# A change to a kernel

A Trainium2 kernel in Tile. Each change is traced through the code before it is run; then its result is given, and at the end why.

## The inputs

From the reference program:

~~~python
kernel_name = 'mk_adj_ffn_d2_adj_256_08e486'
~~~

The reference program's inputs, by name, type and shape:

~~~text
x: float32 [4096, 256]
adj: int32 [4096, 4096]
L0_gnn_W: float32 [4, 256, 64]
L0_gnn_a1: float32 [4, 64]
L0_gnn_a2: float32 [4, 64]
L0_ffn_ln_w: float32 [256]
L0_ffn_ln_b: float32 [256]
L0_ffn_W: float32 [256, 256]
L0_ffn_b: float32 [256]
L1_gnn_t: float32 []
L1_gnn_W1: float32 [4, 256, 64]
L1_gnn_a1: float32 [4, 128]
L1_gnn_W2: float32 [4, 256, 64]
L1_gnn_a2: float32 [4, 128]
L1_ffn_router_w1: float32 [256, 128]
L1_ffn_router_b1: float32 [128]
L1_ffn_router_w2: float32 [128, 6]
L1_ffn_router_b2: float32 [6]
L1_ffn_expert_w1: float32 [6, 256, 256]
L1_ffn_expert_b1: float32 [6, 256]
L1_ffn_expert_w2: float32 [6, 256, 256]
L1_ffn_expert_b2: float32 [6, 256]
L1_ffn_expert_w3: float32 [6, 256, 256]
L1_ffn_expert_b3: float32 [6, 256]
~~~

## The kernel

This version passes the check below. Parts that the changes do not touch are left out, as marked.

~~~python
import functools
import math
from contextlib import ExitStack
import concourse.bass as bass
import concourse.tile as tile
from concourse import mybir
from concourse.masks import make_identity
from concourse._compat import with_exitstack
F32 = mybir.dt.float32
BF16 = mybir.dt.bfloat16
F16 = mybir.dt.float16
I32 = mybir.dt.int32
I8 = mybir.dt.int8
F8 = mybir.dt.float8e4
AF = mybir.ActivationFunctionType
OP = mybir.AluOpType
AX = mybir.AxisListType
PSUM = bass.MemoryType.PSUM
DRAM = bass.MemoryType.DRAM
P = 128
C = 256
KC = C // P
H = 4
D = C // H
E = 6
G = 4
EPS = 1e-5
LEAK = 0.2
ONE8 = float(0x38)
FFN_STEPS = 30
DV = D + 1
SCALE = 2.0**-4
LOW = 2.0**11
TINY = 1e-30
def bcast_rows(ap, n=P):
    return bass.AP(tensor=ap.tensor, offset=ap.offset, ap=[[0, n]] + [list(x) for x in ap.ap])
@with_exitstack
def gnn_ffn_kernel(ctx: ExitStack, tc: tile.TileContext, a: dict, out: bass.AP):
    nc = tc.nc
    x, adj = a["x"], a["adj"]
    N = x.shape[0]
    NT = N // P
    NG = NT // G
    GR = G * P
    NJ = NT // 2
    TR = 2 * P
    NJC = NT // 8
    const = ctx.enter_context(tc.tile_pool(name="const", bufs=1))
    keep = ctx.enter_context(tc.tile_pool(name="keep", bufs=1))
    stream = ctx.enter_context(tc.tile_pool(name="stream", bufs=4))
    dram = ctx.enter_context(tc.tile_pool(name="dram", bufs=1, space=DRAM))
    ident = const.tile([P, P], F32, name="ident")
    make_identity(nc, ident)
    mone = const.tile([P, 1], F32, name="mone")
    nc.gpsimd.memset(mone, -1.0)
    ones = const.tile([2 * H, P], F32, name="ones")
    nc.gpsimd.memset(ones, 1.0)
    lnscale = const.tile([P, 1], F32, name="lnscale")
    nc.gpsimd.memset(lnscale, math.log(SCALE * LOW))
    mhalf = const.tile([P, G], F32, name="mhalf")
    nc.gpsimd.memset(mhalf, -0.5)
    edges = dram.tile([NJC, G, P, 4, 8, TR], F8, name="edges")
    fd = dram.tile([2 * H, N], F32, name="fd")
    x1d = dram.tile([N, C], F32, name="x1d")
    x2d = dram.tile([N, C], F32, name="x2d")
    h1d = dram.tile([N, C], F32, name="h1d")
    x3d = dram.tile([N, C], F32, name="x3d")
    def rows_of(t, g):
        return t[g * GR : (g + 1) * GR, :].rearrange("(r p) c -> p r c", p=P)
    ahead = {}
    def rows_in():
        return stream.tile([P, G * C], F32, name="rows")
    def load_ahead(src, g, view=rows_of):
        t = rows_in().rearrange("p (r c) -> p r c", c=C)
        nc.sync.dma_start(t, view(src, g))
        ahead[g] = t
    def over_std(pool, src):
        st = pool.tile([P, G, 6], F32, name="ln_st")
        mv = pool.tile([P, G, 2], F32, name="ln_mv")
        for r in range(G):
            nc.vector.bn_stats(st[:, r, :], src[:, r, :])
        for r in range(G):
            nc.vector.bn_aggr(mv[:, r, :], st[:, r, :])
        rstd = pool.tile([P, G], F32, name="ln_rstd")
        nc.vector.tensor_scalar(rstd, mv[:, :, 1], EPS, None, op0=OP.add)
        nc.gpsimd.tensor_tensor(rstd, rstd, mhalf, OP.pow)
        return rstd, mv
    def transposed(psum, src, name="tp"):
        ps = psum.tile([P, KC, GR], F32, name=name)
        for k in range(KC):
            for r in range(G):
                nc.tensor.transpose(ps[:, k, r * P : (r + 1) * P], src[:, r, k * P : (k + 1) * P], ident)
        return ps
    mean = const.tile([P, P], F32, name="mean")
    nc.gpsimd.memset(mean, 1.0 / C)
    def weights(tag, W, a_src, a_dst, norm):
        w = keep.tile([P, KC, C + 2 * H], F32, name=f"{tag}_w")
        def load(pool):
            for k in range(KC):
                nc.scalar.dma_start(
                    w[:, k, :C].rearrange("p (h o) -> p h o", h=H),
                    W[:, k * P : (k + 1) * P, :].rearrange("h p o -> p h o"),
                )
            ab = pool.tile([P, 2, H, D], F32, name=f"{tag}_ab")
            nc.scalar.dma_start(ab[:, 0], bcast_rows(a_src))
            nc.scalar.dma_start(ab[:, 1], bcast_rows(a_dst))
            return ab
        def make(pool, small_ps, ab):
            prod = pool.tile([P, 2, H, D], F32, name="prod")
            for k in range(KC):
                wk = w[:, k, :C].rearrange("p (h o) -> p h o", h=H)
                for s in range(2):
                    nc.vector.tensor_tensor(prod[:, s], wk, ab[:, s], OP.mult)
                nc.vector.tensor_reduce(
                    w[:, k, C:].rearrange("p (s h) -> p s h", s=2), prod, axis=AX.X, op=OP.add
                )
            if norm:
                pt = small_ps()[:, : C + 2 * H]
                for k in range(KC):
                    nc.tensor.matmul(pt, mean, w[:, k, :], start=(k == 0), stop=(k == KC - 1))
                for k in range(KC):
                    nc.vector.tensor_tensor(w[:, k, :], w[:, k, :], pt, OP.subtract)
        return w, (load, make)
    def attention(tag, src, norm, w, others, chunks, first, ends, following):
        starts = [sum(chunks[:c]) for c in range(len(chunks))]
        CM = max(chunks)
        with ExitStack() as scope:
            lay = scope.enter_context(tc.tile_pool(name=f"{tag}_lay", bufs=1))
            vals = lay.tile([P, NT, H, 2, 2, DV], F16, name="vals")
            r = lay.tile([P, NT, H], F32, name="r")
            nf2 = lay.tile([P, NT, H], F32, name="nf2")
            hs = lay.tile([P, 1, H, DV], F32, name="hs")
            mask = scope.enter_context(tc.tile_pool(name=f"{tag}_mask", bufs=4))
            fpool = scope.enter_context(tc.tile_pool(name=f"{tag}_f", bufs=2))
            end = None if first else scope.enter_context(tc.tile_pool(name=f"{tag}_end", bufs=1))
            masks, f1b = {}, {}
            pieces = scope.enter_context(tc.tile_pool(name=f"{tag}_pieces", bufs=2)) if first else None
            def load_f1(c, h):
                n0, w = starts[c] * P, chunks[c] * P
                f1b[c, h] = fpool.tile([P, CM * P], F32, name="f1b")
                nc.sync.dma_start(f1b[c, h][:, :w], bcast_rows(fd[h, n0 : n0 + w]))
            def load_mask(c, g):
                m = masks[c, g] = mask.tile([P, 4, 8, TR], F8, name="m")
                nc.sync.dma_start(m, edges[c, g])
            arow, prow = {}, {}
            def load_piece(c, n):
                g, part = n // 4, n % 4
                i0 = c * CM * P + part * TR
                arow[n] = pieces.tile([P, 2, 8 * P], I32, name="rows_a", bufs=3)
                nc.sync.dma_start(
                    arow[n],
                    adj[i0 : i0 + TR, g * 8 * P : (g + 1) * 8 * P].rearrange("(p s) n -> p s n", s=2),
                )
            def to_bytes(n):
                prow[n] = pieces.tile([P, 8 * P, 2], I8, name="rows_p", bufs=2)
                nc.vector.tensor_scalar(
                    prow[n].rearrange("p n s -> p s n"), arow.pop(n), 0, ONE8, op0=OP.is_gt, op1=OP.mult
                )
            def turn(dst, n):
                nc.sync.dma_start_transpose(
                    dst.rearrange("p j n -> p (j n)").bitcast(BF16).rearrange("p (j n) -> p j n", j=8),
                    prow.pop(n).rearrange("p n s -> p (n s)").bitcast(BF16),
                )
            def first_masks(n):
                g, part = n // 4, n % 4
                if part == 0:
                    masks[0, g] = mask.tile([P, 4, 8, TR], F8, name="m")
                to_bytes(n)
                turn(masks[0, g][:, part], n)
                if part == 3:
                    nc.sync.dma_start(edges[0, g], masks[0, g])
            with ExitStack() as ps:
                prep = ps.enter_context(tc.tile_pool(name=f"{tag}_prep", bufs=1))
                work = ps.enter_context(tc.tile_pool(name=f"{tag}_pw", bufs=2))
                ps_h = ps.enter_context(tc.tile_pool(name=f"{tag}_pph", bufs=1, space=PSUM))
                ps_s = ps.enter_context(tc.tile_pool(name=f"{tag}_pps", bufs=1, space=PSUM))
                ps_m = ps.enter_context(tc.tile_pool(name=f"{tag}_ppm", bufs=1, space=PSUM))
                sums = ps_m.tile([P, C], F32, name="sums") if norm else None
                ps_t = ps.enter_context(tc.tile_pool(name=f"{tag}_ppt", bufs=1, space=PSUM))
                xs = None if norm else prep.tile([P, KC, NG], F32, name="xs")
                fs = prep.tile([P, NT, 2 * H], F32, name="fs")
                mb = prep.tile([P, 1, H], F32, name="mb")
                rows, xTs, halves, stds = {}, {}, {}, {}
                def small_ps():
                    return ps_s.tile([P, 512], F32, name="sp")
                def load(g):
                    if g in ahead:
                        rows[g] = ahead.pop(g)
                    else:
                        load_ahead(src, g)
                        rows[g] = ahead.pop(g)
                def columns(g):
# ... lines 193 to 196 left out
                    xT = xTs[g] = work.tile([P, KC, GR], F32, name="xT")
                    if norm:
                        nc.scalar.copy(xT, pt)
                    else:
                        for k in range(KC):
                            nc.scalar.activation(
                                xT[:, k, :], pt[:, k, :], AF.Identity, accum_out=xs[:, k, g : g + 1]
                            )
                def greatest():
                    fm = prep.tile([P, 2 * H], F32, name="fm")
                    nc.vector.tensor_reduce(fm, fs[:, :G, :].rearrange("p t s -> p s t"), axis=AX.X, op=OP.max)
                    pt = small_ps()
                    nc.tensor.transpose(pt[: 2 * H, :P], fm, ident)
                    fx = prep.tile([2 * H, 1], F32, name="fx")
                    nc.vector.tensor_reduce(fx, pt[: 2 * H, :P], axis=AX.X, op=OP.max)
                    dm = prep.tile([2 * H, 2 * H], F32, name="dm")
                    nc.vector.tensor_scalar(dm, ident[: 2 * H, : 2 * H], fx, None, op0=OP.mult)
                    pt = small_ps()
                    nc.tensor.matmul(pt[:, : 2 * H], ones, dm, start=True, stop=True)
                    nc.vector.tensor_copy(mb[:, 0, :], pt[:, H : 2 * H])
                def products(g):
                    xT = xTs.pop(g)
                    phs = []
                    for i in range(G):
                        if i % 2 == 0:
                            phs.append(ps_h.tile([P, 2, 512], F32, name=f"ph{i // 2}"))
# ... lines 223 to 231 left out
                    hc = work.tile([P, G, C], F32, name="hc", bufs=1)
                    for i, ph in enumerate(phs):
                        t = g * G + 2 * i
                        f = ph[:, :, C : C + 2 * H]
                        if norm:
# ... lines 237 to 239 left out
                            )
                        else:
                            nc.vector.tensor_copy(fs[:, t : t + 2, :], f)
                        nc.scalar.copy(hc[:, 2 * i : 2 * i + 2, :], ph[:, :, :C])
                    if g == 0:
                        greatest()
                    gm = work.tile([P, G, H], F32, name="gm")
                    nc.vector.tensor_tensor(gm, fs[:, at, H:], mb.to_broadcast([P, G, H]), OP.subtract)
                    bd = work.tile([P, 2, G, H], F32, name="bd")
                    for part in range(2):
                        nc.scalar.activation(bd[:, part], gm, AF.Exp, bias=lnscale, scale=LEAK if part else 1.0)
                    pt = small_ps()
                    nc.tensor.transpose(
                        pt[: G * 2 * H, :P], fs[:, at, :].rearrange("p t s -> p (t s)"), ident
                    )
                    rows.pop(g)
                    if sums is not None:
                        for i in range(G):
                            nc.tensor.matmul(
                                sums,
                                stds[g][:, i : i + 1].to_broadcast([P, P]),
                                hc[:, i, :],
                                start=(g == 0 and i == 0),
                                stop=(g == NG - 1 and i == G - 1),
                            )
                    rt = work.tile([G * 2 * H, P], F32, name="rt")
# ... lines 266 to 268 left out
                    )
                    if (g + 1) * G == -(-chunks[0] // G) * G:
                        load_f1(0, 0)
                    b = bd
                    if norm:
                        b = work.tile([P, 2, G, H], F32, name="b")
                        nc.gpsimd.tensor_tensor(
                            b, bd, stds.pop(g)[:, None, :, None].to_broadcast([P, 2, G, H]), OP.mult
                        )
                    nc.gpsimd.tensor_scalar(nf2[:, at, :], fs[:, at, H:], -1.0, None, op0=OP.mult)
                    return hc, bd, b
                def upper(g, hc, bd, b):
                    at = slice(g * G, (g + 1) * G)
                    vs = []
                    for part in range(2):
                        v = halves[g, part] = work.tile([P, G, H, DV], F32, name="v", bufs=4)
                        nc.gpsimd.tensor_copy(v[:, :, :, D : D + 1], bd[:, part, :, :, None])
                        vs.append(v)
                    for part in range(2):
                        nc.vector.tensor_tensor(
                            vs[part][:, :, :, :D],
                            hc.rearrange("p i (h o) -> p i h o", h=H),
                            b[:, part, :, :, None].to_broadcast([P, G, H, D]),
                            OP.mult,
                        )
                    for part in range(2):
                        nc.scalar.activation(vals[:, at, :, part, 0, :], vs[part], AF.Copy, scale=1.0 / LOW)
                def lower(g):
                    at = slice(g * G, (g + 1) * G)
                    for part in range(2):
                        nc.vector.scalar_tensor_tensor(
                            vals[:, at, :, part, 1, :].rearrange("p t h c -> p (t h) c"),
                            vals[:, at, :, part, 0, :].rearrange("p t h c -> p (t h) c"),
                            -LOW,
                            halves.pop((g, part)).rearrange("p t h c -> p (t h) c"),
                            op0=OP.mult,
                            op1=OP.add,
                        )
                if first:
                    load_piece(0, 0)
                load(0)
                load(1)
                if first:
                    for n in (1, 2):
                        load_piece(0, n)
                if not first:
                    load_mask(0, 0)
                late = [functools.partial(make, prep, small_ps, get(prep)) for get, make in others]
                for g in range(NG + 2):
# ... lines 318 to 325 left out
                    if g < 2:
                        columns(g)
                    if g == 0 and late:
                        late.pop(0)()
                    if 1 <= g <= NG:
                        upper(g - 1, *now)
                    if first:
                        for n in range(2 * g, min(2 * g + 2, 16)):
                            first_masks(n)
                            if n + 3 < 16:
                                load_piece(0, n + 3)
                    elif g in (2, 4, 6):
                        load_mask(0, g // 2)
                    if g in (3, 5) and late:
                        late.pop(0)()
                nc.vector.tensor_tensor(r, fs[:, :, :H], mb.to_broadcast([P, NT, H]), OP.add)
                nc.scalar.activation(r, r, AF.Exp, scale=1.0 - LEAK)
                pt = sums
                if sums is None:
                    xt = prep.tile([P, KC], F32, name="xt")
                    nc.vector.tensor_reduce(xt, xs, axis=AX.X, op=OP.add)
                    xsb = prep.tile([P, KC, P], F32, name="xsb")
                    nc.gpsimd.tensor_copy(xsb, xt[:, :, None].to_broadcast([P, KC, P]))
                    pt = small_ps()
                    for k in range(KC):
                        nc.tensor.matmul(pt[:, :C], xsb[:, k, :], w[:, k, :C], start=(k == 0), stop=(k == KC - 1))
                nc.scalar.activation(
                    hs[:, 0, :, :D], pt[:, :C].rearrange("p (h o) -> p h o", h=H), AF.Copy, scale=TINY
                )
                nc.gpsimd.memset(hs[:, 0, :, D : D + 1], TINY * N)
            if first:
                end = scope.enter_context(tc.tile_pool(name=f"{tag}_end", bufs=1))
            work = scope.enter_context(tc.tile_pool(name=f"{tag}_work", bufs=2))
            ps_o = scope.enter_context(tc.tile_pool(name=f"{tag}_pso", bufs=1, space=PSUM))
            units = [(c, h, q) for c in range(len(chunks)) for h in range(H) for q in range(NJ)]
            steps, accs = {}, {}
            def step_of(at, s):
                if at >= len(units):
                    return
                c, h, q = units[at]
                if s == 0:
                    steps[at] = work.tile([P, 4, 2, TR], I8, name="st", bufs=4)
                out, f1, f2 = steps[at][:, :, s], f1b[c, h].rearrange("p (b n) -> p b n", n=TR), nf2[:, 2 * q + s, h : h + 1]
                if s == 1 and at % (6 if first and c + 1 < len(chunks) else 3) == 2:
                    nc.vector.tensor_scalar(out, f1, f2, -1.0, op0=OP.is_gt, op1=OP.mult)
                else:
                    nc.scalar.activation(out, f1, AF.Sign, bias=f2, scale=-1.0)
            def split(acc, n):
                return acc[:, :n, : 4 * DV].rearrange("p i (b s c) -> p i b s c", b=2, s=2)
            def lower_sums(i0, n, acc):
                lo = end.tile([P, 4, 2, DV], F32, name="lo", bufs=2)
                nc.scalar.activation(lo[:, :n], split(acc, n)[:, :, :, 1, :], AF.Copy, scale=1.0 / LOW)
                return lo
            def whole_sums(u, lo, i0, n, acc):
                nc.vector.tensor_tensor(
                    u[:, i0 : i0 + n], split(acc, n)[:, :, :, 0, :], lo[:, :n], OP.add
                )
            def close(c, h, u):
                nt, t0 = chunks[c], starts[c]
                begin, finish = ends
                more = begin(t0, nt, h, end)
                v = u[:, :, 0, :]
                nc.vector.tensor_tensor(
                    v[:, :nt], v[:, :nt], r[:, t0 : t0 + nt, h : h + 1].to_broadcast([P, nt, DV]), OP.mult
                )
                yield
                nc.vector.tensor_tensor(v[:, :nt], v[:, :nt], u[:, :nt, 1, :], OP.add)
                yield
                nc.vector.tensor_tensor(v[:, :nt], v[:, :nt], hs[:, :, h, :].to_broadcast([P, nt, DV]), OP.add)
                z = end.tile([P, CM, 1], F32, name="z", bufs=2)
                nc.vector.reciprocal(z[:, :nt], v[:, :nt, D : D + 1])
                yield
                o = v[:, :, :D]
                nc.vector.tensor_tensor(o[:, :nt], v[:, :nt, :D], z[:, :nt].to_broadcast([P, nt, D]), OP.mult)
                yield
                e = end.tile([P, CM, D], F32, name="e")
                nc.scalar.activation(e[:, :nt], o[:, :nt], AF.Exp)
                yield
                finish(t0, nt, h, o[:, :nt], e[:, :nt], more)
                yield
            todo = []
            def make(c):
                load_piece(c, 0)
                load_piece(c, 1)
                for n in range(16):
                    if n + 2 < 16:
                        load_piece(c, n + 2)
                    to_bytes(n)
                    yield
                    t = pieces.tile([P, 8, TR], F8, name="turned", bufs=3)
                    turn(t, n)
                    yield
                    yield
                    nc.sync.dma_start(edges[c, n // 4, :, n % 4], t)
                    yield
            LEAD, LAG = 2, 2
            pairs = {}
            def products(at, k):
                c, h, q = units[at]
                masked = pairs[at]
                for s in range(2):
                    j = 2 * q + s
                    v = vals[:, j, h].rearrange("p b s c -> p (b s c)")
                    i0, n, acc = accs[c, h][k]
                    for i in range(n):
                        at_i = (i0 + i) * P
                        rows = slice(at_i % TR, at_i % TR + P)
                        for part in range(2):
                            cols = slice(2 * part * DV, 2 * (part + 1) * DV)
                            nc.tensor.matmul(
                                acc[:, i, cols],
                                masked[part][:, at_i // TR, s, rows],
                                v[:, cols],
                                start=(j == 0 and part == 0),
                                stop=(j == NT - 1 and part == 1),
                                skip_group_check=True,
                            )
            def space(c, h, k):
                nt = chunks[c]
                n0 = 4 if nt > 6 else nt // 2
                i0, n = ((0, n0), (n0, nt - n0))[k]
                accs.setdefault((c, h), []).append(
                    (i0, n, ps_o.tile([P, (4, CM - 4)[k], 512], F32, name=f"acc{k}"))
                )
            closing, making = None, None
            with tc.manual_schedule(engines={mybir.EngineType.DVE, mybir.EngineType.Activation}):
                for at in range(LEAD):
                    for s in range(2):
                        step_of(at, s)
                for at in range(len(units) + LAG):
                    b = at - LAG
                    bc, bh, bq = units[b] if b >= 0 else (0, 0, -1)
                    before = units[b - 1][:2] if b > 0 and bq == 0 else None
                    if before:
                        u = end.tile([P, CM, 2, DV], F32, name="u")
                    if at < len(units):
                        c, h, q = units[at]
                        if q == 0 and h == 0 and first and c + 1 < len(chunks):
                            making = make(c + 1)
                        if q == 4 and at + NJ < len(units):
                            load_f1(*units[at + NJ - 4][:2])
                    los = []
                    for k in range(2):
                        if before:
                            los.append(lower_sums(*accs[before][k]))
                        step_of(at + LEAD, k)
                    if before:
                        whole_sums(u, los[0], *accs[before][0])
                    if at < len(units):
                        pairs[at] = [work.tile([P, 4, 2, TR], F8, name=f"m{part}", bufs=4) for part in range(2)]
                        whole, step, above, below = (
                            t.bitcast(I32).rearrange("p b s n -> p b (s n)")
                            for t in (
                                masks[c, q // 4][:, :, 2 * (q % 4) : 2 * (q % 4) + 2],
                                steps.pop(at),
                                *pairs[at],
                            )
                        )
                        nc.vector.tensor_tensor(above, step, whole, OP.bitwise_and)
                    if before:
                        whole_sums(u, los[1], *accs[before][1])
                        accs.pop(before)
                        closing = close(*before, u)
                    if at < len(units):
                        nc.vector.tensor_tensor(below, whole, above, OP.bitwise_xor)
                    if b >= 0:
                        for k in range(2):
                            if bq == 0:
                                space(bc, bh, k)
                            products(b, k)
                        pairs.pop(b)
                        if bh == H - 1 and bq % 4 == 3 and bc + 1 < len(chunks):
                            load_mask(bc + 1, bq // 4)
                        if bq in (1, 2, 3, 4, 6, 8) and closing is not None:
                            next(closing)
                    if making is not None:
                        next(making, None)
                    if at == len(units) - (8 if first else 4):
                        for g in range(3 if first else 2):
                            load_ahead(*following[:1], g, *following[1:])
            c, h, q = units[-1]
            u = end.tile([P, CM, 2, DV], F32, name="u")
            for k in range(2):
                whole_sums(u, lower_sums(*accs[c, h][k]), *accs[c, h][k])
            for _ in close(c, h, u):
                pass
    def to_rows(dst, src=None):
        def block(x, t, n, h):
            return x[t * P : (t + n) * P, h * D : (h + 1) * D].rearrange("(r p) d -> p r d", p=P)
        def begin(t, n, h, work):
            if src is not None:
                old = work.tile([P, 8, D], F32, name="old")
                nc.sync.dma_start(old[:, :n], block(src, t, n, h))
                return old[:, :n]
        def finish(t, n, h, u, e, old):
            if src is None:
                nc.vector.tensor_scalar(u, u, 0.0, -1.0, op0=OP.max, op1=OP.add)
            else:
                nc.vector.scalar_tensor_tensor(u, u, 0.0, old, op0=OP.max, op1=OP.add)
            nc.vector.scalar_tensor_tensor(e, e, 1.0, u, op0=OP.min, op1=OP.add)
            nc.sync.dma_start(block(dst, t, n, h), e)
# ... lines 527 to 529 left out
    for n in range(2):
        av = a[f"L1_gnn_a{n + 1}"]
        for got, to in zip(weights(f"g{n + 1}", a[f"L1_gnn_W{n + 1}"], av[:, :D], av[:, D:], not n), (gw, makers)):
            to.append(got)
    attention("g0", x, True, w0, [make, *makers], [8, 8, 8, 8], True, to_rows(x1d, x), [x1d])
    with ExitStack() as scope:
        one = scope.enter_context(tc.tile_pool(name="f_one", bufs=1))
        wT = one.tile([P, C], F32, name="wT")
        w16 = one.tile([P, 2, C], F16, name="w16")
        scale = one.tile([P, 2], F32, name="scale")
        under = one.tile([P, 2, G], F32, name="under")
        eps = one.tile([P, 2], F32, name="eps")
        nc.gpsimd.memset(eps[:, :1], EPS)
        nc.gpsimd.memset(eps[:, 1:], EPS * 1e-4)
        bias = one.tile([P, C], F32, name="bias")
        last = one.tile([P, C], F32, name="last")
        y = one.tile([P, NT, C], F32, name="y")
        work = scope.enter_context(tc.tile_pool(name="f_work", bufs=3))
        small = scope.enter_context(tc.tile_pool(name="f_small", bufs=6))
        x1 = {}
        def load(g):
            if g not in ahead:
                load_ahead(x1d, g)
            x1[g] = ahead.pop(g)
        measured, rates = {}, {}
        def measure(g):
            st = small.tile([P, G, 6], F32, name="x_st")
            mv = measured[g] = small.tile([P, G, 2], F32, name="x_mv")
            for r in range(G):
                nc.vector.bn_stats(st[:, r, :], x1[g][:, r, :])
            for r in range(G):
                nc.vector.bn_aggr(mv[:, r, :], st[:, r, :])
        def rate(g):
            mv = measured.pop(g)
            rs = small.tile([P, G], F32, name="x_rs")
            nc.scalar.activation(rs, mv[:, :, 1], AF.Identity, scale=1e-4, bias=eps[:, 1:])
            nc.gpsimd.tensor_tensor(rs, rs, mhalf, OP.pow)
            nm = small.tile([P, G], F32, name="x_nm")
            nc.gpsimd.tensor_tensor(nm, mv[:, :, 0], rs, OP.mult)
            nc.gpsimd.tensor_scalar(nm, nm, -1.0, None, op0=OP.mult)
            rates[g] = rs, nm
        def init(g):
            t = x1.pop(g)
            rs, nm = rates.pop(g)
            for r in range(G):
                nc.scalar.activation(
                    y[:, g * G + r, :], t[:, r, :], AF.Identity, scale=rs[:, r : r + 1], bias=nm[:, r : r + 1]
                )
        for g in range(4):
            load(g)
        with tc.tile_pool(name="f_prep", bufs=1) as prep, tc.tile_pool(name="f_pps", bufs=1, space=PSUM) as pps:
            ln = prep.tile([2 * KC, P], F32, name="ln")
            nc.scalar.dma_start(ln[:KC], a["L0_ffn_ln_w"].rearrange("(k p) -> k p", p=P))
            nc.scalar.dma_start(ln[KC:], a["L0_ffn_ln_b"].rearrange("(k p) -> k p", p=P))
            wr = prep.tile([P, KC, C], F32, name="wr")
# ... lines 585 to 591 left out
            ps = pps.tile([P, 2 * KC], F32, name="ps_ln")
            nc.tensor.transpose(ps, ln, ident[: 2 * KC, : 2 * KC])
            lnT = prep.tile([P, 2 * KC], F32, name="lnT")
            nc.vector.tensor_scalar(lnT, ps, 100.0, None, op0=OP.mult)
            lbb = prep.tile([P, KC, P], F32, name="lbb")
            nc.vector.tensor_copy(lbb, lnT[:, KC:, None].to_broadcast([P, KC, P]))
            ps = pps.tile([P, KC, C], F32, name="ps_w")
# ... lines 599 to 601 left out
            raw = prep.tile([P, KC, C], F32, name="raw")
            nc.vector.tensor_copy(raw, ps)
            ps = pps.tile([P, C], F32, name="ps_b")
# ... lines 605 to 610 left out
            ps = pps.tile([P, C], F32, name="ps_m")
# ... lines 612 to 615 left out
            sq = prep.tile([P, KC, C], F32, name="sq")
            nc.vector.tensor_tensor(sq, raw, raw, OP.mult)
            ps = pps.tile([P, C], F32, name="ps_m")
            for k in range(KC):
                nc.tensor.matmul(ps, mean, sq[:, k, :], start=(k == 0), stop=(k == KC - 1))
            far = prep.tile([P, 4], F32, name="far")
# ... lines 622 to 626 left out
            big = prep.tile([P, 2], F32, name="big")
# ... lines 628 to 633 left out
            bits = prep.tile([P, 2], I32, name="bits")
# ... lines 635 to 638 left out
            inv = prep.tile([P, 2], F32, name="inv")
# ... lines 640 to 651 left out
        ps_t = scope.enter_context(tc.tile_pool(name="f_pst", bufs=2, space=PSUM))
        ps_o = scope.enter_context(tc.tile_pool(name="f_pso", bufs=2, space=PSUM))
        th, zs, mvs, rs, zT, zT16, pos = {}, {}, {}, {}, {}, {}, {}
        units = FFN_STEPS * NG
        def slot(at):
            if 0 < at and at + 3 < NG:
                load(at + 3)
            g = at - (units - NG - 4)
            if 0 <= g < NG // 2:
                load(g)
            elif NG // 2 <= g < NG:
                x1[g] = work.tile([P, G, C], F32, name="x1", bufs=NG - NG // 2)
                nc.sync.dma_start(x1[g], rows_of(x1d, g))
            u = at - 3
            if 0 <= u < units:
                z = zs.pop(u)
                pt = ps_t.tile([P, GR], F32, name="tp")
                for r in range(G):
                    nc.tensor.transpose(pt[:, r * P : (r + 1) * P], z[:, r, :P], ident)
            u = at - 5
            if 0 <= u < units:
                g = u % NG
                po, rstd = pos.pop(u), rs.pop(u)
                end = u >= units - NG
                for r in range(G):
                    nc.vector.scalar_tensor_tensor(
                        y[:, g * G + r, :],
                        po[:, r, :],
                        rstd[:, r : r + 1],
                        last if end else bias,
                        op0=OP.mult,
                        op1=OP.add,
# ... lines 684 to 686 left out
            if 0 <= u < units:
                z = zs[u] = work.tile([P, G, C], F32, name="z")
                nc.scalar.activation(z, th.pop(u), AF.Silu, scale=0.01)
                z16 = work.tile([P, 2, G, P], F16, name="z16", bufs=4)
# ... lines 691 to 694 left out
                zT16[u] = work.tile([P, 2 * G, P], F16, name="zT16", bufs=4)
                nc.sync.dma_start_transpose(zT16[u], z16.rearrange("p s r c -> p (s r c)"))
            if at < units:
                g = at % NG
                th[at] = work.tile([P, G, C], F32, name="th", bufs=4)
                nc.scalar.activation(th[at], y[:, g * G : (g + 1) * G, :], AF.Tanh, scale=0.01)
                ins = nc.gpsimd.tensor_tensor(th[at], th[at], y[:, g * G : (g + 1) * G, :], OP.add)
                if lower is not None:
                    tc.add_manual_dep(
# ... lines 704 to 708 left out
            if 0 <= u < units:
                st = small.tile([P, G, 6], F32, name="z_st")
                mv = small.tile([P, G, 2], F32, name="z_mv")
                for r in range(G):
                    nc.vector.bn_stats(st[:, r, :], z[:, r, :])
                for r in range(G):
                    nc.vector.bn_aggr(mv[:, r, :], st[:, r, :])
                mvs[u] = mv
            u = at - 3
            if 0 <= u < units:
                zT[u] = work.tile([P, GR], F32, name="zT")
                nc.scalar.copy(zT[u], pt)
                rs[u] = small.tile([P, G], F32, name="z_rs")
                nc.scalar.activation(rs[u], mvs.pop(u)[:, :, 1], AF.Identity, bias=eps[:, :1])
                nc.gpsimd.tensor_tensor(rs[u], rs[u], mhalf, OP.pow)
                nc.gpsimd.tensor_tensor(rs[u], rs[u], under[:, int(u >= units - NG), :], OP.mult)
            if at + 2 < NG:
                rate(at + 2)
# ... lines 727 to 731 left out
            if 0 <= u < units:
                src, src16 = zT.pop(u), zT16.pop(u)
                po = pos[u] = ps_o.tile([P, G, C], F32, name="po")
                for r in range(G):
                    nc.tensor.matmul(po[:, r, :], src[:, r * P : (r + 1) * P], wT, start=True, stop=False)
                    for part in range(2):
                        for other in range(2):
                            nc.tensor.matmul(
                                po[:, r, :],
                                src16[:, part * G + r, :],
                                w16[:, other, :],
                                start=False,
                                stop=(part == 1 and other == 1),
                            )
            u = at - 5
            if units - NG <= u < units:
                g = u % NG
                t = x1.pop(g)
# ... lines 750 to 760 left out
        ):
            for at in range(units):
                slot(at)
        for at in range(units, units + 6):
            slot(at)
    RH = a["L1_ffn_router_w1"].shape[1]
# ... lines 767 to 772 left out
    NB = 1 + 2 * KC * E
# ... lines 774 to 776 left out
        at = 1 + i * KC * E
# ... lines 778 to 781 left out
    def runs_of(t, g):
        return t[g * GR : (g + 1) * GR, :].rearrange("(p r) c -> p r c", r=G)
    for n in range(2):
        attention(
            f"g{n + 1}",
            h1d if n else x2d,
            not n,
            gw[n],
            [],
            [8, 8, 8, 8],
            False,
            to_rows(x3d, x2d) if n else to_rows(h1d),
            [x3d, runs_of] if n else [h1d],
        )
    with ExitStack() as scope:
        T = 2 * N // TR + E - 1
        T2 = 2 * T
        one = scope.enter_context(tc.tile_pool(name="m_one", bufs=1))
        bT = one.tile([P, NB], F32, name="bT")
        acc = one.tile([P, NT, C], F32, name="acc")
        ws = one.tile([P, 2, NT], F32, name="ws")
        bsel = one.tile([P, T, 2 * KC], F32, name="bsel")
        expert = one.tile([P, T], I32, name="expert")
        dest = one.tile([P, T2], I32, name="dest")
        source = one.tile([P, T2], I32, name="source")
        ew = [one.tile([P, E, KC, C], F32, name=f"ew{i}") for i in range(3)]
        b3 = one.tile([P, E, C], F32, name="b3")
        nd = dram.tile([N, C], F32, name="nd")
        yd = dram.tile([2 * N + T * TR, C], F32, name="yd")
        with ExitStack() as rs:
            work = rs.enter_context(tc.tile_pool(name="r_work", bufs=2))
            rone = rs.enter_context(tc.tile_pool(name="r_one", bufs=1))
            psum = rs.enter_context(tc.tile_pool(name="r_ps", bufs=1, space=PSUM))
            ps_t = rs.enter_context(tc.tile_pool(name="r_pst", bufs=2, space=PSUM))
            def bank(name):
                return psum.tile([P, 512], F32, name=name)
# ... lines 818 to 820 left out
            lg = rone.tile([P, NT, E], F32, name="lg")
            rows, stds, fTs, rhs = {}, {}, {}, {}
            for g in range(NG + 2):
# ... lines 824 to 828 left out
                if 2 <= g:
# ... lines 830 to 833 left out
                    rh = rhs[g - 2] = work.tile([RH, GR], F32, name="rh")
                    nc.scalar.activation(rh, ps[:RH], AF.Relu, bias=bT[:RH, 0:1])
                if 1 <= g <= NG:
# ... lines 837 to 839 left out
                    nmr = work.tile([P, G], F32, name="nmr")
                    nc.vector.scalar_tensor_tensor(nmr, mv[:, :, 0], -1.0, rstd, op0=OP.mult, op1=OP.mult)
                    n = work.tile([P, G, C], F32, name="n")
# ... lines 843 to 847 left out
                    fT = fTs[u] = work.tile([P, KC, GR], F32, name="fT")
# ... lines 849 to 869 left out
            def numbers(name, pattern, base, step, dtype=F32):
                shape = [P] + [n for _, n in pattern]
                ti = rone.tile(shape, I32, name=f"{name}_i")
                nc.gpsimd.iota(ti, pattern=[list(x) for x in pattern], base=base, channel_multiplier=step)
                tf = rone.tile(shape, dtype, name=name)
                nc.gpsimd.tensor_copy(tf, ti)
                return tf
            HB = NT // 2
            along = numbers("along", [(1, max(T, N // TR))], 0, 0)
            along16 = numbers("along16", [(1, P), (0, HB)], 0, 0, F16)
            place = numbers("place", [(P, T2)], 2 * N + GR, 1)
            code = rone.tile([P, 2, NT, 2], F16, name="code")
# ... lines 882 to 886 left out
            before = rone.tile([P, P], F32, name="before")
# ... lines 888 to 891 left out
            before16 = rone.tile([P, P], BF16, name="before16")
            nc.gpsimd.tensor_copy(before16, before)
            all16 = rone.tile([P, P], BF16, name="all16")
            nc.gpsimd.memset(all16, 1.0)
            def over(t, n=NT, m=E):
                return t[:, :, None].to_broadcast([P, n, m])
            def best(src, name):
                t = rone.tile([P, NT], F32, name=name)
                nc.vector.tensor_reduce(t, src, axis=AX.X, op=OP.max)
                return t
            nc.vector.tensor_tensor(lg, lg, over(best(lg, "lmax")), OP.subtract)
            nc.scalar.activation(lg, lg, AF.Exp)
            tot = rone.tile([P, NT], F32, name="tot")
# ... lines 905 to 907 left out
            order = rone.tile([P, NT, E], F32, name="order")
            for e in range(E):
                nc.gpsimd.memset(order[:, :, e : e + 1], float(E - e))
            hot = rone.tile([P, 2, NT, E], F32, name="hot")
# ... lines 912 to 920 left out
            any_ = rone.tile([P, E, NT], BF16, name="any")
            nc.vector.tensor_tensor(any_.rearrange("p e t -> p t e"), hot[:, 0], hot[:, 1], OP.add)
            upto = rone.tile([P, E, NT], BF16, name="upto")
            below = rone.tile([P, E, NT], BF16, name="below")
            flat = [t.rearrange("p e t -> p (e t)") for t in (any_, upto, below)]
            nc.vector.tensor_tensor_scan(flat[1], flat[0], flat[0], 0.0, OP.add, OP.max)
            nc.vector.tensor_tensor(below, upto, any_, OP.subtract)
            psb, psw = bank("ps_s"), bank("ps_l")
            nc.tensor.matmul(psb[:, :E], all16, below[:, :, 0], start=True, stop=True)
            nc.tensor.matmul(psb[:, E : 2 * E], all16, upto[:, :, NT - 1], start=True, stop=True)
            nc.tensor.matmul(psw[:, : NT * E], before16, flat[0], start=True, stop=False)
            nc.tensor.matmul(psw[:, : NT * E], all16, flat[2], start=False, stop=True)
            ends = rone.tile([P, 2, E], F32, name="ends")
            nc.vector.tensor_copy(ends, psb[:, : 2 * E].rearrange("p (s e) -> p s e", s=2))
            count = rone.tile([P, E], F32, name="count")
            nc.vector.tensor_tensor(count, ends[:, 1], ends[:, 0], OP.subtract)
            many = rone.tile([P, E, N // TR], F32, name="many")
            nc.vector.scalar_tensor_tensor(
                many,
                along[:, None, : N // TR].to_broadcast([P, E, N // TR]),
                float(TR),
                count[:, :, None].to_broadcast([P, E, N // TR]),
                op0=OP.mult,
                op1=OP.is_lt,
            )
            tiles = rone.tile([P, E], F32, name="tiles")
            nc.vector.tensor_reduce(tiles, many, axis=AX.X, op=OP.add)
            first = rone.tile([P, E], F32, name="first")
            nc.vector.tensor_tensor_scan(first, tiles, tiles, 0.0, OP.add, OP.max)
            nc.vector.tensor_tensor(first, first, tiles, OP.subtract)
            shift = rone.tile([P, E], F32, name="shift")
            nc.vector.scalar_tensor_tensor(shift, first, float(TR), ends[:, 0], op0=OP.mult, op1=OP.subtract)
            at_ = rone.tile([P, E, NT], F32, name="at_")
            nc.vector.tensor_tensor(
                at_, psw[:, : NT * E].rearrange("p (e t) -> p e t", e=E), over(shift, E, NT), OP.add
            )
            mine = rone.tile([P, 2, NT, E], F32, name="mine")
            for i in range(2):
                nc.vector.tensor_tensor(mine[:, i], hot[:, i], at_.rearrange("p e t -> p t e"), OP.mult)
            pos = rone.tile([P, 2, NT], F32, name="pos")
            nc.vector.tensor_reduce(pos, mine, axis=AX.X, op=OP.add)
            posi = rone.tile([P, 2, NT], I32, name="posi")
            nc.vector.tensor_copy(posi, pos)
            nc.vector.tensor_scalar(posi, posi, 7, None, op0=OP.arith_shift_right)
            hi = rone.tile([P, 2, NT], F16, name="hi")
            nc.vector.tensor_copy(hi, posi)
            lo = rone.tile([P, 2, NT], F16, name="lo")
            nc.vector.scalar_tensor_tensor(lo, hi, -float(P), pos, op0=OP.mult, op1=OP.add)
            psi = bank("ps_r")
            for b in range(2 * NT // HB):
                i, t0 = b // 2, b % 2 * HB
                here = slice(t0, t0 + HB)
                ohl = work.tile([P, P, HB], F16, name="ohl")
# ... lines 974 to 976 left out
                ohh = work.tile([P, T2, HB], F32, name="ohh")
# ... lines 978 to 982 left out
                for t in range(HB):
                    nc.tensor.matmul(
                        psi[:, : 2 * T2],
                        ohl[:, :, t],
                        two[:, :, t, :],
                        start=(b == 0 and t == 0),
                        stop=(b == 2 * NT // HB - 1 and t == HB - 1),
                    )
            lst = rone.tile([P, T2, 2], F32, name="lst")
            nc.vector.tensor_copy(lst, psi[:, : 2 * T2].rearrange("p (n w) -> p n w", w=2))
            none = rone.tile([P, T2], F32, name="none")
            nc.vector.scalar_tensor_tensor(none, lst[:, :, 1], 0.0, place, op0=OP.is_equal, op1=OP.mult)
            df = rone.tile([P, T2], F32, name="df")
            nc.vector.scalar_tensor_tensor(df, lst[:, :, 1], float(GR), lst[:, :, 0], op0=OP.mult, op1=OP.add)
            nc.vector.scalar_tensor_tensor(df, df, -float(GR), none, op0=OP.add, op1=OP.add)
            sf = rone.tile([P, T2], F32, name="sf")
# ... lines 999 to 1002 left out
            seen = rone.tile([P, T, E - 1], F32, name="seen")
            nc.vector.tensor_tensor(
                seen,
                along[:, :T, None].to_broadcast([P, T, E - 1]),
                first[:, None, 1:].to_broadcast([P, T, E - 1]),
                OP.is_ge,
            )
            ex = rone.tile([P, T], F32, name="ex")
            nc.vector.tensor_reduce(ex, seen, axis=AX.X, op=OP.add)
            nc.vector.tensor_copy(expert, ex)
            ohe = rone.tile([P, T, E], F32, name="ohe")
# ... lines 1014 to 1016 left out
            sel = rone.tile([P, T, 2 * KC, E], F32, name="sel")
# ... lines 1018 to 1030 left out
        work = scope.enter_context(tc.tile_pool(name="m_work", bufs=3))
        ps_t = scope.enter_context(tc.tile_pool(name="m_pst", bufs=2, space=PSUM))
        ps_h = scope.enter_context(tc.tile_pool(name="m_psh", bufs=2, space=PSUM))
        ps_o = scope.enter_context(tc.tile_pool(name="m_pso", bufs=2, space=PSUM))
        rows, xT, hT, which, held = {}, {}, {}, {}, {}
        scatters = []
        def gather(i):
            rows[i] = work.tile([P, 2, C], F32, name="gx", bufs=4)
            for r in range(2):
                nc.gpsimd.indirect_dma_start(
                    out=rows[i][:, r, :],
                    out_offset=None,
                    in_=nd[:, :],
                    in_offset=bass.IndirectOffsetOnAxis(ap=source[:, 2 * i + r : 2 * i + r + 1], axis=0),
                )
        def turn(i):
            src = rows.pop(i)
            pt = ps_t.tile([P, KC, TR], F32, name="pt")
            for k in range(KC):
                for r in range(2):
                    nc.tensor.transpose(pt[:, k, r * P : (r + 1) * P], src[:, r, k * P : (k + 1) * P], ident)
            xT[i] = work.tile([P, KC, TR], F32, name="xT")
            nc.vector.tensor_copy(xT[i], pt)
        def fetch(i):
            which[i] = nc.values_load(
                expert[0:1, i : i + 1],
                engines=[mybir.EngineType.PE, mybir.EngineType.DVE, mybir.EngineType.Activation],
                min_val=0,
                max_val=E - 1,
                skip_runtime_bounds_check_because="a count of E - 1 comparisons",
            )
            held[i] = []
            for layer, copy in enumerate((nc.vector.tensor_copy, nc.scalar.copy)):
                held[i].append(work.tile([P, KC, C], F32, name=f"w{layer}"))
                copy(held[i][layer], ew[layer][:, bass.DynSlice(which[i], 1)].rearrange("p o k c -> p (o k) c"))
        def hidden(i, layer, src):
            ph = ps_h.tile([P, KC, TR], F32, name=f"ph{layer}")
# ... lines 1068 to 1077 left out
            hT[i] = work.tile([P, KC, TR], F32, name=f"h{layer}")
            for o in range(KC):
                b = bsel[:, i, layer * KC + o : layer * KC + o + 1]
                if layer == 0:
                    nc.scalar.activation(hT[i][:, o, :], ph[:, o, :], AF.Relu, bias=b)
                else:
                    nc.vector.tensor_scalar(hT[i][:, o, :], ph[:, o, :], b, 0.0, op0=OP.add, op1=OP.max)
        def result(i):
            src = hT.pop(i)
            po = ps_o.tile([P, 2, C], F32, name="po")
# ... lines 1088 to 1097 left out
            y = work.tile([P, 2, C], F32, name="ye")
# ... lines 1099 to 1132 left out
        def back(g, i):
            y = work.tile([P, G, C], F32, name="y", bufs=8)
            nc.sync.dma_start(y, runs_of(yd, i * NG + g))
            return y
# ... lines 1137 to 1148 left out
_INS = [
# ... lines 1150 to 1155 left out
def kernel(**inputs):
# ... lines 1157 to 1161 left out
    for name in _INS:
        v = _np.ascontiguousarray(inputs[name])
        arrays[f"in_{name}_dram"] = v
        args[name] = nc.dram_tensor(
            f"in_{name}_dram", v.shape, mybir.dt.from_np(v.dtype), kind="ExternalInput"
        ).ap()
    out = nc.dram_tensor("out_0_dram", arrays["in_x_dram"].shape, F32, kind="ExternalOutput").ap()
# ... lines 1169 to 1173 left out
~~~

## The check

Each version is built for the chip and then run in the instruction-level simulator with its race detector on. The run must end, and the outputs must be finite and agree with the reference within bounds. A version can fail by a data race, a semaphore race, a deadlock, NaN or inf, wrong values, a read of memory that it has not written, or a refusal by the build. The simulator fills memory that was never written with NaN and refuses most reads of bytes that still belong to an earlier tile. Tile gives a tile its slot at its first write; tiles of one tag take their slots in the order in which the code first writes them, while other ready work may be reordered; a deadlock over slots is found when the kernel is built.

## Change 1, to the kernel above

~~~diff
--- before.py
+++ after.py
@@ -42,7 +42,8 @@
     NT = N // P
     NG = NT // G
     GR = G * P
-    NJ = NT // 2
+    JU = 4
+    NJ = NT // JU
     TR = 2 * P
     NJC = NT // 8
     const = ctx.enter_context(tc.tile_pool(name="const", bufs=1))
@@ -364,9 +365,11 @@
                     return
                 c, h, q = units[at]
                 if s == 0:
-                    steps[at] = work.tile([P, 4, 2, TR], I8, name="st", bufs=4)
-                out, f1, f2 = steps[at][:, :, s], f1b[c, h].rearrange("p (b n) -> p b n", n=TR), nf2[:, 2 * q + s, h : h + 1]
-                if s == 1 and at % (6 if first and c + 1 < len(chunks) else 3) == 2:
+                    steps[at] = work.tile([P, 4, JU, TR], I8, name="st", bufs=4)
+                out = steps[at][:, :, s]
+                f1 = f1b[c, h].rearrange("p (b n) -> p b n", n=TR)
+                f2 = nf2[:, JU * q + s, h : h + 1]
+                if s == JU - 1 and at % 5 < (2 if first and c + 1 < len(chunks) else 4):
                     nc.vector.tensor_scalar(out, f1, f2, -1.0, op0=OP.is_gt, op1=OP.mult)
                 else:
                     nc.scalar.activation(out, f1, AF.Sign, bias=f2, scale=-1.0)
@@ -411,20 +414,18 @@
                     if n + 2 < 16:
                         load_piece(c, n + 2)
                     to_bytes(n)
-                    yield
                     t = pieces.tile([P, 8, TR], F8, name="turned", bufs=3)
                     turn(t, n)
                     yield
-                    yield
                     nc.sync.dma_start(edges[c, n // 4, :, n % 4], t)
                     yield
-            LEAD, LAG = 2, 2
+            LEAD, LAG = 1, 1
             pairs = {}
             def products(at, k):
                 c, h, q = units[at]
                 masked = pairs[at]
-                for s in range(2):
-                    j = 2 * q + s
+                for s in range(JU):
+                    j = JU * q + s
                     v = vals[:, j, h].rearrange("p b s c -> p (b s c)")
                     i0, n, acc = accs[c, h][k]
                     for i in range(n):
@@ -450,7 +451,7 @@
             closing, making = None, None
             with tc.manual_schedule(engines={mybir.EngineType.DVE, mybir.EngineType.Activation}):
                 for at in range(LEAD):
-                    for s in range(2):
+                    for s in range(JU):
                         step_of(at, s)
                 for at in range(len(units) + LAG):
                     b = at - LAG
@@ -462,26 +463,23 @@
                         c, h, q = units[at]
                         if q == 0 and h == 0 and first and c + 1 < len(chunks):
                             making = make(c + 1)
-                        if q == 4 and at + NJ < len(units):
-                            load_f1(*units[at + NJ - 4][:2])
+                        if q == 2 and at + NJ < len(units):
+                            load_f1(*units[at + NJ - 2][:2])
                     los = []
                     for k in range(2):
                         if before:
                             los.append(lower_sums(*accs[before][k]))
-                        step_of(at + LEAD, k)
+                        for s in range(JU // 2):
+                            step_of(at + LEAD, k * JU // 2 + s)
                     if before:
                         whole_sums(u, los[0], *accs[before][0])
                     if at < len(units):
-                        pairs[at] = [work.tile([P, 4, 2, TR], F8, name=f"m{part}", bufs=4) for part in range(2)]
-                        whole, step, above, below = (
+                        pairs[at] = [steps.pop(at).bitcast(F8), work.tile([P, 4, JU, TR], F8, name="below", bufs=3)]
+                        whole, above, below = (
                             t.bitcast(I32).rearrange("p b s n -> p b (s n)")
-                            for t in (
-                                masks[c, q // 4][:, :, 2 * (q % 4) : 2 * (q % 4) + 2],
-                                steps.pop(at),
-                                *pairs[at],
-                            )
+                            for t in (masks[c, q * JU // 8][:, :, JU * q % 8 : JU * q % 8 + JU], *pairs[at])
                         )
-                        nc.vector.tensor_tensor(above, step, whole, OP.bitwise_and)
+                        nc.vector.tensor_tensor(above, above, whole, OP.bitwise_and)
                     if before:
                         whole_sums(u, los[1], *accs[before][1])
                         accs.pop(before)
@@ -494,13 +492,13 @@
                                 space(bc, bh, k)
                             products(b, k)
                         pairs.pop(b)
-                        if bh == H - 1 and bq % 4 == 3 and bc + 1 < len(chunks):
-                            load_mask(bc + 1, bq // 4)
-                        if bq in (1, 2, 3, 4, 6, 8) and closing is not None:
+                        if bh == H - 1 and bq % 2 == 1 and bc + 1 < len(chunks):
+                            load_mask(bc + 1, bq // 2)
+                        if 0 < bq < 7 and closing is not None:
                             next(closing)
                     if making is not None:
                         next(making, None)
-                    if at == len(units) - (8 if first else 4):
+                    if at == len(units) - (4 if first else 2):
                         for g in range(3 if first else 2):
                             load_ahead(*following[:1], g, *following[1:])
             c, h, q = units[-1]
~~~

### Trace

1. Diff hunks in order.
 - `JU = 4; NJ = NT // JU`. With chunks `[8, 8, 8, 8]`, NT = 32, so NJ goes from 16 to 8. Units become 4·4·8 = 128, and each chunk has 32.
 - `step_of`: tag `st` becomes [P, 4, 4, 256] I8, bufs 4. The `nf2` index becomes `JU * q + s`, and the choice between VectorE and ScalarE changes.
 - `make(c)`: four yields per piece become two.
 - `LEAD, LAG = 1, 1`; `products` loops over four `s`.
 - Loop: the `load_f1` trigger, the `step_of` calls, `pairs` made of the step tile viewed as F8 plus tag `below` (bufs 3), and an in-place AND.
 - The triggers of `load_mask`, `next(closing)` and `load_ahead`.

2. Indices. The largest `nf2` index is 4·7+3 = 31, inside NT = 32. `masks[c, q * JU // 8]` gives group q//2. `JU * q % 8` parses as (4q)%8, which is 0 for even q and 4 for odd q, so the slices are 0:4 and 4:8 of 8. In `products`, `j = JU * q + s` visits 0..31 once per head, so `start=(j == 0 and part == 0)` and `stop=(j == NT - 1 and part == 1)` each still hit once per output block.

3. Do all four step columns get written before they are read? The prologue runs `step_of(0, 0..3)`. In each trip, `k * JU // 2 + s` gives 0, 1 for k=0 and 2, 3 for k=1, all for unit at+1. The tile is made at s=0. At at=127, `step_of(128, ..)` returns at its length test. Trip 128 skips the `at < len(units)` blocks and does `products(127)`. Nothing is left unwritten.

4. Is the step value still correct as an F8 operand? ScalarE writes Sign as +1, 0 or -1 in I8, which is bytes 0x01, 0x00 or 0xFF; VectorE writes 0 or -1. A mask byte is 0x38 or 0. The AND gives 0x38 only for 0xFF, since 0x01 & 0x38 = 0. The in-place `tensor_tensor(above, above, whole, OP.bitwise_and)` has identical input and output patterns in I32, so each word is read and rewritten at its own address. The Trainium skill's scalar-operand page on the Vector engine says raw-bit AND is exact on the 32-bit lane. Then `below = whole ^ above` reads the updated step tile, which is what it needs. The matmul slices `masked[part][:, at_i // TR, s, rows]` from an F8 view of the same shape.

5. Lifetimes of `st`, now also read by TensorE. Tile k is first written in trip k-1 and takes the slot of tile k-4, whose products are traced in trip k-3. That is earlier, so the wait points backward. `below` tile k is written in trip k and reuses tile k-3, whose products are traced in trip k-2. Again backward. `pairs[at]` is indexed at `products(b)` with b = at-1 and popped there, so both views survive until used. The accesses go through the tiles, so Tile draws the semaphores.

6. Could the fixed order of VectorE and ScalarE form a cycle with TensorE? Take at=9, b=8, bq=0, before=(0,0). `lower_sums` on ScalarE waits for products of unit 7, traced in trip 8; those need `below(7)`, from trip 7. The first VectorE sum follows, then `above(9)`, whose steps were made in trip 8, then the second sum. `space` and `products(8)` come last and need acc0/acc1 (bufs 1) freed by the sums just traced. All edges go backward in program order, so no cycle.

7. `load_f1` at q=2 names units[at+6], which is q=0 of the next head. The first reader is `step_of(at + 1)` in the q=7 trip, five trips later. The slot (bufs 2) belonged to the previous head, whose last step reader was traced at its q=6 trip. The guard `at + NJ < len(units)` fails first at at=122, the last head, which has no successor.

8. `close` has six yields, and `0 < bq < 7` gives six `next` calls, so the sixth runs `finish` at bq=6. `u` (bufs 1) is next allocated at the following bq=0, after that. The last head is closed by the final `for _ in close`.

9. `make(c+1)` now needs 2·16 = 32 calls, and a chunk supplies 32. In local trip numbers, piece n is turned at trip 2n and stored at 2n+1; piece 15 is stored at trip 31, before the generator is replaced at trip 32. Buffer counts: `rows_a` holds n, n+1, n+2 in 3 slots; `rows_p` n reuses n-2, turned two pieces earlier; `turned` n reuses n-3, already stored. The extra `next(making, None)` in chunk 3 ends quietly.

10. Is an edge group read before it is stored? `load_mask(c+1, bq//2)` fires at bh=3, bq=1, 3, 5, 7, which is local trips 26, 28, 30, 32. Stores for groups 0..3 finish at trips 7, 15, 23, 31. Close for group 3, but the store is traced first and Tile orders the DRAM tile. Slot side: old group g is read by VectorE at h=3, q=2g and 2g+1, trips 24+2g and 25+2g; the reload is at 26+2g. New group 0 is used at trip 32, and group 3 at trip 38. Every reload sits after the old readers and before the new ones.

11. `load_ahead` at trip 124 (first) reads x1d groups 0..2, token tiles 0..11, so chunks 0 and 1. Chunk 1's last head finishes at bc=2, bh=0, bq=6, trip 71. For the later layers, groups 0 and 1 are chunk 0 rows, long written.

12. SBUF in the first attention's main phase, bytes per partition.
 - const about 1632; keep 3·2112 = 6336; stream 16384.
 - lay 66560+512+512+1056 = 68640; masks 32768; f1b 8192.
 - pieces 24576+4096+6144 = 34816; end 4160+4160+64+2048+2048 = 12480.
 - work: `st` 4·4096 + `below` 3·4096 = 28672, formerly 24576.

 The sum is 209920 against about 208 KiB (the SBUF page's usable figure), leaving about 2,900. Lines 527–529 are left out; three lines there must also introduce `w0`, `gw` and `makers`, and `w0` is already counted. It fits, narrowly. The later attentions lack `pieces`. PSUM stays at 4+4 banks.

13. PSUM bits: column blocks 0:130 and 130:260 share a bank; only part 0 at j=0 has `start`, so part 1 finds cleared bits and overwrites, as the PSUM page describes. The new inner loop keeps that order.

14. Weighing: no fault was found. The tightest places are the about 2,900 spare bytes and the step tile becoming a matmul operand; the latter is closed by `bufs=4` with `products(b, k)` one trip behind. The forecast is a pass, with the residual risk in the space total and the hidden lines.

Verdict before the run: it passes the check (chance of passing: 87 in 100).

### Result

The version passed the check. It also gave the right result on a Trainium2 chip.

## Why change 1 passed

A near version produced NaN or inf:

~~~text
NonfiniteError: edges_79 has 262144 nan elements, 25%
~~~

From that version to this one:

~~~diff
--- before.py
+++ after.py
@@ -415,9 +415,9 @@
                         load_piece(c, n + 2)
                     to_bytes(n)
-                    yield
                     t = pieces.tile([P, 8, TR], F8, name="turned", bufs=3)
                     turn(t, n)
                     yield
                     nc.sync.dma_start(edges[c, n // 4, :, n % 4], t)
+                    yield
             LEAD, LAG = 1, 1
             pairs = {}
~~~

The likeliest place to break was the shortened generator `make(c)`. With `NJ = NT // JU` = 8, a chunk has 4·8 = 32 units, so `next(making, None)` runs 32 times before `making = make(c + 1)` replaces the generator.

In the passing version, to_bytes and `turn(t, n)` share one call, and the store to `edges[c, n // 4, :, n % 4]` takes the next. Piece 15 is turned on call 31 and stored on call 32, in local trip 31. `load_mask(bc + 1, bq // 2)` for group 3 follows in local trip 32.

The near version also yields twice per piece, but places the first yield between to_bytes and the turn and has none after the store. Piece 15's store therefore moves to call 33. For chunks 1 and 2 the generator has been replaced by then. For chunk 3 call 33 does occur, but after the mask read has been traced.

A group read holds 128·4·8·256 = 1,048,576 elements; one missing part is 262,144, exactly the message's 25%. The message does not name the chunk; chunk 1, met first, is likely.

The rule comes from the code's call count and from the check's NaN fill of unwritten memory.

The trace in hindsight. Step 9 decided it: 32 calls needed, 32 supplied, with piece 15 stored at trip 31. Step 10 added that group 3 is read at trip 32. Both counts recompute, as do the space sum of 209920 bytes and the slot distances in step 5. The pass settles step 12's doubt over the left-out lines 527–529: the build found space. It also settles that the step tile, viewed as F8, serves as a matmul operand.

To carry over. When yields move in a generator driven once per loop trip, count the calls up to its last store, not just the yields, and compare that with the trip that replaces the generator and the trip that reads the stored data.
